# A change to a kernel

A Trainium2 kernel in raw Bass. Each change is traced through the code before it is run; then its result is given, and at the end why.

## The inputs

From the reference program:

~~~python
kernel_name = 'mk_audio_tower_d1_tok_audfeat256_r4_3b5fea'
~~~

The reference program's inputs, by name, type and shape:

~~~text
x: float32 [4, 750, 128]
L0_tok_kernel: float32 [3, 128, 64]
L0_tok_bias: float32 [64]
L0_tok_beta: float32 [64]
L0_tok_moving_mean: float32 [64]
L0_tok_moving_var: float32 [64]
L0_attn_Wqkv: float32 [64, 1536]
L0_attn_bqkv: float32 [1536]
L0_attn_W0: float32 [512, 64]
L0_attn_b0: float32 [64]
L0_ffn_w1s: float32 [255, 64]
L0_ffn_b1s: float32 [255]
L0_ffn_w2s: float32 [255, 64, 64]
L0_ffn_b2s: float32 [255, 64]
~~~

## The kernel

This version passes the check below. Parts that the changes do not touch are left out, as marked.

~~~python
from contextlib import ExitStack
import numpy as np
import concourse.bass as bass
from concourse import mybir
B, NIN, CIN = 4, 750, 128
TAPS, D = 3, 64
N = NIN - TAPS + 1
H = 8
NPAIR = H // 2
DEPTH = 8
NODES = 2 ** DEPTH - 1
LEAVES = 2 ** (DEPTH - 1)
P = 128
NT = -(-N // P)
# ... lines 15 to 21 left out
HALF = 125
KST = [CLASS_AT[c] + HALF * h for c in CLASSES for h in range(2)]
TOKEN0 = [3 * HALF * h + c for c in CLASSES for h in range(2)]
TT = B * NT
XP = 125
XB = NIN // XP
T = B * N
LN_GROUPS = (((0, 0), (0, 1), (0, 2), (1, 1), (1, 2), (1, 3)), ((0, 3), (0, 4), (0, 5), (1, 0), (1, 4), (1, 5)),
# ... lines 30 to 32 left out
PAD = 752
XW = T + 2
LN_GROUPS = (((0, 0), (0, 1), (0, 2), (1, 1), (1, 2), (1, 3)), ((0, 3), (0, 4), (0, 5), (1, 0), (1, 4), (1, 5)),
             tuple((2, t) for t in range(NT)), tuple((3, t) for t in range(NT)))
GROUPS_FOR = {"q": (1, 2, 2, 2), "k": (1, 2, 3, 3), "v": (3, 4, 4, 4)}
G = 32
OVG = 96
STAT = LEAVES * G
SLOTS = STAT + OVG * G
ST_TILES, OV_TILES = STAT // P, OVG * G // P
F_TILES = ST_TILES + OV_TILES
C_ONE, C_H, C_ID = D, D + 1, 2 * D + 1
RW = C_ID + 1
E1 = D + 1
TH = 3 * HALF
BIG = 1 << 20
LN_EPS, BN_EPS = 1e-5, 1e-3
# ... lines 50 to 55 stand in the diff
                                mybir.dt.int32, mybir.dt.uint32)
    ALU = mybir.AluOpType
    ACT = mybir.ActivationFunctionType
    X = mybir.AxisListType.X
    ctx = ExitStack()
    with ctx:
        def sb(name, shape, dt=f32):
            return ctx.enter_context(nc.sbuf_tensor(name, shape, dt))
        def sem(name):
            return ctx.enter_context(nc.semaphore(name))
# ... lines 66 to 72 left out
        wlow = pool_a[:, 0:LOWN * E1]
        xhT = sb("xhT", [P, XW], f16)
# ... lines 75 to 81 left out
        pre = sb("pre", [P, 6144])
# ... lines 83 to 91 stand in the diff
        prod = va[:, 3 * H * D:7 * H * D].rearrange("p (r n) -> p r n", r=4)
# ... lines 93 to 97 left out
        sq = sb("sq", [P, NT, D])
# ... lines 99 to 101 left out
        zrow = sb("zrow", [P, RW])
# ... lines 103 to 105 left out
        bn = sb("bn", [P, 2, D])
# ... lines 107 to 112 left out
        cb = sb("cb", [35, H * D], f16)
# ... lines 114 to 118 left out
        idh = sb("idh", [P, P], f16)
        tri = sb("tri", [P, P], bf16)
        tri_i = sb("tri_i", [P, P], bf16)
# ... lines 122 to 128 stand in the diff
        ln1 = sb("ln1", [P, 2, 4, NT])
# ... lines 130 to 144 stand in the diff
        warm = sb("warm", [1, 1])
# ... lines 146 to 155 left out
        xsT = qk[:].rearrange("p j n -> p (j n)")[:, 0:3 * 512].rearrange("p (r c) -> p r c", r=3)
        NO = 12
        yo = pre[:, 0:NO * D].rearrange("p (r c) -> p r c", r=NO)
        Z = [ctx.enter_context(nc.psum_tensor(f"Z{i}", [P, 1024], f32)) for i in range(4)]
# ... lines 160 to 173 left out
        (s_full, s_fa, s_fd, s_score, s_exp, s_first, s_pf, s_max, s_qc, s_kc, s_lo, s_prod, s_mhi, s_ch, s_cl, s_cb) = [sem(n) for n in (
            "bank_filled", "bank_freed_by_act", "bank_freed_by_dve", "scores", "exps", "first_qk_out", "first_qk", "maxima", "qk_hi_q", "qk_hi_k", "qk_lo", "qk_prod",
            "vw0_hi", "bias_row_hi", "bias_row_lo", "bias_rows")]
# ... lines 177 to 185 left out
        (s_path, s_thr, s_dg, s_vn, s_xt, s_lam, s_goff, s_slot, s_rs2, s_wc) = [sem(n) for n in (
            "path_matrix", "path_thresholds", "new_groups", "group_slots", "slot_terms", "group_leaf", "group_offsets",
            "slots", "ln2_rstd", "w1_columns")]
        (s_b0, s_bnp, s_bn, s_bq8, s_z7, s_zl, s_abs, s_xp, s_xc, s_y, s_yv, s_wy, s_sl, s_yo) = [sem(n) for n in (
            "b0_in", "bn_by_feature", "bn_ready", "q_bias_ready", "w7_zeros", "low_zeros", "gate_abs", "xs_T", "xsT_copied", "y_ready", "y_moved", "weighted", "levels_summed", "rows_out")]
# ... lines 191 to 193 left out
            def link(ins):
                n[0] += 1
                ins.then_inc(s, 1)
                engine.wait_ge(s, n[0])
            return link
# ... lines 199 to 205 stand in the diff
            if 1 <= u <= NU and i < 3:
# ... lines 207 to 234 stand in the diff
            return [whole(f) for f in fills(u, i) if f[0] != "d" or f[2] == 2]
        BY_ACT = ("q", "k", "xb", "xh", "wt", "cb", "w1", "t")
# ... lines 237 to 243 left out
        order, freed = list(FIRST), {}
# ... lines 245 to 254 left out
        def full(f):
            return s_full, number[f] + 1
        def zone(f):
            return E[number[f] % 2]
        def evacuated(kind, w):
            return freed[kind, w, 2] if w >= 2 else (s_first, 2 * w + "qk".index(kind) + 1)
        def xhat_ready(n):
# ... lines 262 to 276 stand in the diff
            xv = x.rearrange("b (p j) c -> p b j c", j=XB)
            def load_x(b):
                sp.dma_start(xin[:, b * XB:(b + 1) * XB, :], xv[:, b]).then_inc(s_xin[b], 16)
            load_x(0)
            sp.wait_ge(s_xin[0], 16)
            load_x(1)
            sp.wait_ge(s_par, 16 * 5)
            sp.dma_start(wst[D:P, :], Wqkv).then_inc(s_w, 16)
# ... lines 285 to 304 left out
            def h_in(b, groups):
                for g in groups:
                    sp.wait_ge(s_hw[g], 16 * len(hrow[g]))
                sp.wait_ge(s_id, 3)
                for t in range(NT):
                    m = min(HALF, CLASS_N[CLASSES[t // 2]] - HALF * (t % 2))
                    r0 = b * N + TOKEN0[t]
                    sp.dma_start(xrow[0:m, b * NT + t, C_H:C_ID], hbuf[r0:r0 + 3 * m - 2:3, :]).then_inc(s_hr[b], 16)
            wv = w2s.rearrange("n d o -> d n o")
            for w in range(NU):
# ... lines 315 to 318 left out
                for half_ in range(2):
# ... lines 320 to 322 left out
                    for a in range(2):
                        src = slice(a * D, (a + 1) * D)
                        sp.dma_start(qst[dst, r, a, 0:N], hl[src, c, 0, half_, 0:N]).then_inc(s_st[r], 16)
                sp.wait_ge(s_lo, 2 * w + 2)
                for half_ in range(2):
                    dst = slice(half_ * D, (half_ + 1) * D)
                    for a in range(2):
                        src = slice(a * D, (a + 1) * D)
                        sp.dma_start(kst[dst, r, :, a, 0:N], hl[src, c, 1, :, 0:N]).then_inc(s_st[r], 16)
# ... lines 332 to 343 stand in the diff
                    sp.dma_start(rows.rearrange("(t p) c -> p t c", p=P),
                                 zrow[:].unsqueeze(1).to_broadcast([P, F_TILES, RW])).then_inc(s_fill, 16)
                if w == 7:
                    sp.dma_start(w7[0:D, :].rearrange("p (n o) -> p n o", o=E1)[:, :, 0:D],
                                 wv[:, LEAVES - 1:, :]).then_inc(s_tab, 16)
                    sp.wait_ge(s_z7, 1)
                    sp.dma_start(w7[D:D + 1, :].rearrange("p (n o) -> p n o", o=E1)[:, :, 0:D],
                                 b2s[LEAVES - 1:, :].unsqueeze(0)).then_inc(s_tab, 16)
            sp.wait_ge(s_score, 2 * NT * NU)
            tv = wlow.rearrange("p (e o) -> p e o", o=E1)[:, :, 0:D]
# ... lines 354 to 360 stand in the diff
                    for i, lv in enumerate(lvs):
                        n = 2 ** lv
                        for r in range(m // n):
                            sp.dma_start(dst[:, r::m // n, i, :], src[:, n - 1:2 * n - 1, :]).then_inc(s_low, 16)
            rv = rows.rearrange("(t p) c -> p t c", p=P)
            sp.wait_ge(s_segs, 16 * TT)
# ... lines 367 to 385 left out
        def _(pool):
# ... lines 387 to 402 left out
            pool.sem_inc(s_bnp, 1)
            gp.memset(ones[:], 1.0)
            gp.memset(zrow[:], 0.0)
            gp.memset(xhT[:, T:XW], 0.0)
# ... lines 407 to 413 stand in the diff
            gp.memset(cb[:], 0.0)
# ... lines 415 to 423 left out
            gp.affine_select(out=tri_i[:], in_=tri[:], compare_op=ALU.is_ge, fill=0.0, base=0,
                             pattern=[[1, P]], channel_multiplier=-1)
            link(gp.affine_select(out=tri[:], in_=tri[:], compare_op=ALU.is_gt, fill=0.0, base=0,
# ... lines 427 to 433 stand in the diff
            def x_lo(b):
                pool.wait_ge(s_hi, b + 1)
                gp.tensor_tensor(xhl[:, b % 2, :, 1, :], xn[:, b % 2], xhl[:, b % 2, :, 0, :],
                                 ALU.subtract).then_inc(s_xhl, 1)
            def rstd1(b):
                pool.wait_ge(s_sum, b + 1)
# ... lines 440 to 446 stand in the diff
                pool.wait_ge(s_hr[b], 16 * NT)
                hv = xrow[0:XP, b * NT:(b + 1) * NT, C_H:C_ID]
                gp.tensor_tensor(hv, hv, b0r[0:XP].unsqueeze(1).to_broadcast([XP, NT, D]), ALU.add).then_inc(s_hb, 1)
# ... lines 450 to 457 left out
            def path_matrix():
                gp.iota(giota[:], pattern=[[1, LEAVES]], base=0, channel_multiplier=0,
                        allow_small_or_imprecise_dtypes=True)
                gp.iota(col[:, c_n1], pattern=[[0, 1]], base=1, channel_multiplier=1, allow_small_or_imprecise_dtypes=True)
                gp.iota(col[:, c_j32], pattern=[[0, 1]], base=0, channel_multiplier=G, allow_small_or_imprecise_dtypes=True)
                gp.iota(col[:, c_jm], pattern=[[0, 1]], base=-1, channel_multiplier=G, allow_small_or_imprecise_dtypes=True)
                link(gp.memset(col[:, c_w], float(LEAVES)))
                for lv in range(1, DEPTH):
                    link(gp.affine_select(out=col[:, c_w], in_=col[:, c_w], compare_op=ALU.is_ge,
                                          fill=float(LEAVES // 2 ** lv), base=2 ** lv - 2, pattern=[[0, 1]],
                                          channel_multiplier=-1))
                link(gp.tensor_tensor(col[:, c_a], col[:, c_n1], col[:, c_w], ALU.mult))
                link(gp.tensor_scalar(col[:, c_a], col[:, c_a], -float(LEAVES), 1.0, ALU.add, ALU.mult))
                link(gp.tensor_scalar(col[:, c_mid], col[:, c_w], 0.5, 0.0, ALU.mult, ALU.add))
                link(gp.tensor_tensor(col[:, c_mid], col[:, c_mid], col[:, c_a], ALU.add))
                link(gp.tensor_tensor(col[:, c_end], col[:, c_w], col[:, c_a], ALU.add))
                for n, (c, f) in enumerate(((c_a, -1.0), (c_mid, 2.0), (c_end, -1.0))):
                    link(gp.tensor_scalar(pth[:, n, :], giota[:], col[:, c], f, ALU.is_ge, ALU.mult))
                link(gp.tensor_tensor(pth[:, 0, :], pth[:, 0, :], pth[:, 1, :], ALU.add))
                link(gp.tensor_tensor(pth[:, 0, :], pth[:, 0, :], pth[:, 2, :], ALU.add))
                link(gp.affine_select(out=pathb[:], in_=pth[:, 0, :], compare_op=ALU.is_ge, fill=0.0, base=LEAVES - 2,
                                      pattern=[[0, LEAVES]], channel_multiplier=-1))
                link(gp.tensor_scalar(pathr[:], pathb[:], 0.5, 1.0, ALU.is_ge, ALU.mult))
                pool.sem_inc(s_path, 1)
            def w1_columns(t, n):
                return t[0:E1].rearrange("p (e o) -> p e o", o=E1)[:, n, D]
            def leaf_columns():
                pool.wait_ge(*freed["w1", 0])
                pool.wait_ge(s_b1, 16)
                link(gp.tensor_copy(w1_columns(w7, slice(0, LEAVES)), w1T[:, LEAVES - 1:NODES]))
                pool.sem_inc(s_wc, 1)
# ... lines 489 to 519 left out
            def add_heads(b, t):
# ... lines 521 to 524 left out
                hv = xrow[0:XP, k, C_H:C_ID]
# ... lines 526 to 529 left out
            def add_pair(w):
                pool.wait_ge(s_wyv, NT * (B - 1) + 2 * (w - LASTB) + 2)
                if w == LASTB:
                    pool.wait_ge(s_hb, B)
                hv = xrow[0:XP, TT - NT:TT, C_H:C_ID]
                pw = pair_prod[0:XP, w % 2]
                link(gp.tensor_tensor(hv, hv, pw[:, :, 0, :], ALU.add))
                gp.tensor_tensor(hv, hv, pw[:, :, 1, :], ALU.add).then_inc(s_hy, 1)
                pool.wait_ge(s_hy, NT * (B - 1) + w - LASTB + 1)
# ... lines 539 to 545 left out
            def ln2_rstd(b):
                pool.wait_ge(s_ss2, b + 1)
                link(gp.tensor_scalar(ln2[:, 2, :], ln2[:, 1, :], 1.0 / D, LN_EPS, ALU.mult, ALU.add))
                link(gp.tensor_tensor(ln2[:, 3, :], ln2[:, 2, :], half[:, 0:NT], ALU.pow))
            def ln2_x(b):
                bt = slice(b * NT, (b + 1) * NT)
                gp.tensor_tensor(xrow[:, bt, 0:D], cent[:, 0],
                                 ln2[:, 3, :].unsqueeze(2).to_broadcast([P, NT, D]), ALU.mult).then_inc(s_xh2, 1)
            def scatter(t, slots, done):
                gp.indirect_dma_start(rows, bass.IndirectOffsetOnAxis(slots[0:XP, t:t + 1].bitcast(u32), 0),
                                      xrow[0:XP, t, :], None, bounds_check=SLOTS - 1,
                                      oob_is_err=False).then_inc(done, 16)
            def own_slots(b):
                if b == 0:
                    pool.wait_ge(s_fill, 16)
                pool.wait_ge(s_slot, b + 1)
                for t in range(b * NT, (b + 1) * NT):
# ... lines 563 to 616 stand in the diff
            groups = pool.value_load(nact[0:1, 0:1], min_val=0, max_val=OVG)
# ... lines 618 to 629 left out
        def _(pe):
            mm = nc.tensor.matmul
            pe.wait_ge(s_id, 1)
            def take(f):
                if number[f] >= 2:
                    pe.wait_ge(*freed[order[number[f] - 2]])
                return zone(f)
            def x_blocks(b, z):
                pe.wait_ge(s_sgn, b + 1)
                xp = z[:, 0:384].bitcast(bf16).rearrange("p (j n) -> p j n", j=XB)
                for j in range(XB):
                    last = nc.tensor.transpose(xp[:, j, 0:XP], sgn[:, b * XB + j, :], idb[0:XP, 0:XP])
# ... lines 642 to 647 stand in the diff
                                  start=(k == 0), stop=(k == TAPS - 1))
                return last
            def xhat_T(g, z):
                pe.wait_ge(s_xhl, g + 1)
                xp = z[:, 0:384].bitcast(f16)
                for j in range(NT):
# ... lines 654 to 669 stand in the diff
                pe.wait_ge(*xhat_ready(GROUPS_FOR[kind][b]))
# ... lines 671 to 719 left out
            def pair_out(w, n):
# ... lines 721 to 723 left out
                for t in range(4 * n, min(4 * n + 4, NT)):
                    r0, g = v_tile(b, t)
                    zt = z[0:XP, t % 4 * P:(t % 4 + 1) * P]
# ... lines 727 to 754 left out
            def leaf_match(b, n):
                z = take(("A", b, n))
                pe.wait_ge(*freed["L", b, n])
                mm(z[:, 0:TH], pathb[:], gT[:, n * TH:(n + 1) * TH], start=True, stop=True).then_inc(s_full, 1)
            def group_prefix(b):
                z = take(("pf", b))
                pe.wait_ge(s_dg, b + 1)
                for n, m in enumerate((tri, tri_i, ones)):
                    mm(z[:, n:n + 1], m[:], db[:, 0:1], start=True, stop=False)
                    last = mm(z[:, n:n + 1], ones[:], db[:, 1:2], start=False, stop=True)
                last.then_inc(s_full, 1)
# ... lines 766 to 773 stand in the diff
                n = 2 * NT * u + i
                z = Z[n % 3]
# ... lines 776 to 825 left out
            pe.wait_ge(s_bn, 1)
            pe.wait_ge(s_wq, 3)
# ... lines 828 to 834 stand in the diff
            pe.wait_ge(s_first, 1)
            for f in FIRST:
# ... lines 837 to 843 left out
            pe.wait_ge(*freed["sl", B - 1])
            mm(Z[3][0:32, 512:512 + OVG], ones[:, 0:32], ind[:], start=True, stop=True).then_inc(s_lam, 1)
            tv = wlow.rearrange("p (e o) -> p e o", o=E1)
# ... lines 847 to 853 stand in the diff
                    pe.wait_ge(s_xc, m - 1)
                for t in range(4):
                    last = nc.tensor.transpose(Z[0][0:D + 1, 512 * (m % 2) + t * P:512 * (m % 2) + (t + 1) * P],
# ... lines 857 to 922 left out
        def _(act):
            sc_ = nc.scalar
# ... lines 925 to 937 left out
            def x_hi(b):
                act.wait_ge(s_xn, b + 1)
                if b >= 2:
                    act.wait_ge(*(full(("xh", b - 2)) if b > 2 else (s_xhp, 1)))
                sc_.copy(xhl[:, b % 2, :, 0, :], xn[:, b % 2]).then_inc(s_hi, 1)
            def xhat_copy(b, z):
                xp = z[:, 0:384].bitcast(f16)
                j = 0
                while j < NT:
                    xb, t = LN_GROUPS[b][j]
# ... lines 948 to 1008 left out
            def exps(u, i):
# ... lines 1010 to 1014 left out
                sc_.activation(z, z, ACT.Exp, bias=nm[0:XP, u % 4, i:i + 1],
                               accum_out=sm[0:XP, u % 4, i:i + 1]).then_inc(s_exp, 1)
            def diag_exp(w):
# ... lines 1018 to 1033 stand in the diff
            x_hi(0)
            act.wait_ge(s_xhp, 1)
            xhat_copy(0, Z[2]).then_inc(s_xhT, 1)
            act.wait_ge(s_bq8, 1)
            first_out("q", 0, Z[3])
            first_out("k", 0, Z[0])
            first_out("q", 1, Z[1])
# ... lines 1041 to 1062 stand in the diff
                if m >= 3:
                    act.wait_ge(s_y, banks(4 * (m - 2)))
                sc_.copy(xsT[0:D + 1, m % 3, :], Z[0][0:D + 1, 512 * (m % 2):512 * (m % 2) + 512]).then_inc(s_xc, 1)
# ... lines 1066 to 1092 left out
        def _(dve):
            v = nc.vector
            link = chain(dve, vs)
            def signs(b):
                dve.wait_ge(s_xin[b], 16)
                v.tensor_scalar(sgn[:, b * XB:(b + 1) * XB, :], xin[:, b * XB:(b + 1) * XB, :], 0.0, 0.5,
                                ALU.is_ge, ALU.subtract).then_inc(s_sgn, 1)
            signs(0)
# ... lines 1101 to 1124 stand in the diff
                v.tensor_copy(hl[:, w % 2, n, 0, 0:N], (q32, k32)[n][:, w % 2, 0:N]).then_inc((s_qc, s_kc)[n], 1)
            def first_lo(kind):
                n = "qk".index(kind)
                dve.wait_ge((s_qc, s_kc)[n], 1)
                v.tensor_tensor(hl[:, 0, n, 1, 0:N], (q32, k32)[n][:, 0, 0:N], hl[:, 0, n, 0, 0:N],
                                ALU.subtract).then_inc(s_lo, 1)
            def normalise(b):
                l = ln1[:, b % 2]
                dve.wait_ge(s_rs, b + 1)
                if b >= 2:
# ... lines 1135 to 1141 stand in the diff
                gs = slice(g * H * D, (g + 1) * H * D)
                v.tensor_tensor(wq[:, 1, gs].rearrange("p (h d) -> p h d", h=H),
                                wst[:, gs].rearrange("p (d h) -> p h d", h=H),
                                wq[:, 0, gs].rearrange("p (h d) -> p h d", h=H), ALU.subtract).then_inc(s_wq, 1)
            dve.wait_ge(s_bq, 32)
            for a in range(2):
                hs = slice(a * D, (a + 1) * D)
# ... lines 1149 to 1165 stand in the diff
                v.tensor_reduce(nm[0:XP, u % 4, i:i + 1], Z[n % 3][0:XP, 0:N], X, ALU.max,
                                negate=True).then_inc(s_max, 1)
            def diag_shift(w):
                dve.wait_ge(s_max, 2 * NT * (w + 1))
                dve.wait_ge(*full(("d", w)))
# ... lines 1171 to 1193 left out
            def weigh_pair(w, n):
# ... lines 1195 to 1199 left out
                ts = slice(4 * n, min(4 * n + 4, NT))
# ... lines 1201 to 1207 left out
            def last_heads(w):
                hv = xrow[0:XP, TT - NT:TT, C_H:C_ID]
# ... lines 1210 to 1216 left out
                v.tensor_tensor(mw[:, 1, gs], zone(("wm", g))[:, 0:H * D], mw[:, 0, gs],
                                ALU.subtract).then_inc(s_fd, 1)
# ... lines 1219 to 1221 left out
            def right_turns(b, n):
                dve.wait_ge(*full(("L", b, n)))
                if b:
                    dve.wait_ge(*full(("A", b - 1, n)))
                v.tensor_scalar(gT[:, n * TH:(n + 1) * TH], zone(("L", b, n))[:, 0:TH], 0.0, None,
                                ALU.is_gt).then_inc(s_fd, 1)
            def leaf_of_token(b, n):
                dve.wait_ge(*full(("A", b, n)))
# ... lines 1230 to 1255 stand in the diff
                z = zone(("pf", b))
                link(v.tensor_scalar(col[:, c_new], z[:, 0:1], float(G), float(STAT + 1), ALU.mult, ALU.add))
                link(v.tensor_copy(col[:, c_end], z[:, 1:2]))
                if b == B - 1:
                    link(v.tensor_copy(nact[:], z[0:1, 2:3]))
# ... lines 1261 to 1283 stand in the diff
                    diag_shift(f[1])
                elif kind == "yt":
# ... lines 1286 to 1313 left out
            def ln2_last_x():
                bt = slice((B - 1) * NT, TT)
                dve.wait_ge(s_rs2, 1)
                v.tensor_tensor(xrow[:, bt, 0:D], cent[:, 0],
                                ln2[:, 3, :].unsqueeze(2).to_broadcast([P, NT, D]), ALU.mult).then_inc(s_xh2, 1)
            for u in range(NU + NPAIR):
                b, ph = u // NPAIR - 1, u % NPAIR
# ... lines 1321 to 1355 stand in the diff
            link(v.tensor_scalar(lamq[:], lamq[:], LEAVES - 1, None, ALU.bitwise_and))
# ... lines 1357 to 1392 left out
def kernel(**inputs):
# ... lines 1394 to 1398 left out
    for name in _INS:
        a = np.ascontiguousarray(inputs[name])
        arrays[f"in_{name}"] = a
        args.append(nc.dram_tensor(f"in_{name}", a.shape, _mybir.dt.from_np(a.dtype), kind="ExternalInput").ap())
# ... lines 1403 to 1408 left out
~~~

## The check

Each version is built for the chip and then run in the instruction-level simulator with its race detector on. The run must end, and the outputs must be finite and agree with the reference within bounds. A version can fail by a data race, a semaphore race, a deadlock, NaN or inf, wrong values, a read of memory that it has not written, or a refusal by the build. The simulator fills memory that was never written with NaN and refuses most reads of bytes that still belong to an earlier tile.

## Change 1, to the kernel above

~~~diff
--- before.py
+++ after.py
@@ -50,6 +50,7 @@
 T03, T45 = 0, 4 * 2 ** 3
 T6 = T45 + 2 * 2 ** 5
 LOWN = T6 + 2 ** 6 + 2
+LOWZ = 2
 LOW = ((T03, (0, 1, 2, 3)), (T45, (4, 5)), (T6, (6,)))
 def tower(nc, x, k_tok, bias, beta, mean, var, Wqkv, bqkv, W0, b0, w1s, b1s, w2s, b2s, rows, hbuf, out):
     f32, f16, bf16, i32, u32 = (mybir.dt.float32, mybir.dt.float16, mybir.dt.bfloat16,
@@ -83,9 +84,8 @@
         xin = pre[0:XP, 0:B * XB * CIN].rearrange("p (j c) -> p j c", c=CIN)
         xT = pre[:, 3072:3072 + B * NIN // 2].bitcast(bf16).rearrange("p (r n) -> p r n", r=B)
         hn = pre[:, 4608:6144].rearrange("p (b t d) -> p b t d", b=B, t=NT)
-        Ct, Xt, T1, T2 = [pre[:, NIN * n:NIN * (n + 1)] for n in range(4)]
         gT = pre[:, 3072:3072 + TH].bitcast(bf16)
-        mT = pre[:, 3072 + TH:3072 + 2 * TH].bitcast(bf16)
+        mT, Ct, Xt = [pre[:, 3072 + TH * n:3072 + TH * (n + 1)].bitcast(f16) for n in (1, 2, 3)]
         mw = va[:, 0:3 * H * D].bitcast(f16).rearrange("p (a n) -> p a n", a=2)
         wst = va[:, 3 * H * D:6 * H * D]
         wvT = va[0:D, 6 * H * D:8 * H * D].rearrange("p (h a c) -> p h a c", h=H, a=2)
@@ -122,7 +122,6 @@
         ones = sb("ones", [P, P], bf16)
         sel = sb("sel", [P, 2])
         valid = sb("valid", [P, NT])
-        dup_out = sb("dup_out", [P, NT])
         nm = sb("nm", [P, 4, 2 * NT])
         sm = sb("sm", [P, 4, 2 * NT])
         at = sb("at", [P, 8, 2 * NT])
@@ -130,15 +129,18 @@
         ln2 = sb("ln2", [P, 4, NT])
         slot = sb("slot", [P, TT], i32)
         slf = sb("slf", [P, NT])
+        beyond = sb("beyond", [P, NT, 3])
+        leaf = sb("leaf", [P, 6])
+        leaf16 = sb("leaf16", [P, 2, 6], f16)
+        one16 = sb("one16", [P, 2], f16)
         ogi = sb("ogi", [P, 2], i32)
         (c_thr, c_jm, c_j32, c_last, c_new, c_cap, c_d0, c_d1, c_cnt, c_grp, c_on, c_dn, c_up, c_end, c_w, c_n1, c_a,
-         c_mid) = [slice(n, n + 1) for n in range(18)]
-        col = sb("col", [P, 18])
+         c_mid, c_new0) = [slice(n, n + 1) for n in range(19)]
+        col = sb("col", [P, 19])
         db = sb("db", [P, 2], bf16)
         pathb = sb("pathb", [P, LEAVES], bf16)
         pathr = sb("pathr", [P, LEAVES], bf16)
         pth = sb("pth", [P, 3, LEAVES])
-        onef = sb("onef", [P, 1])
         giota = sb("giota", [P, LEAVES])
         ind = sb("ind", [P, OVG], bf16)
         gw = sb("gw", [P, 4, DEPTH])
@@ -199,7 +201,7 @@
         NU = B * NPAIR
         AHEAD = 2
         LASTB = NU - NPAIR
-        FIRST = [("xb", 2), ("xb", 3), ("cv", 2)]
+        FIRST = [("xb", 2), ("xb", 3), ("cv", 1)]
         def fills(u, i):
             b, ph = u // NPAIR - 1, u % NPAIR
             f = []
@@ -207,28 +209,32 @@
                 f.append(("d", u - 1, i))
             if u + AHEAD < NU and 3 <= i <= 6:
                 f.append(("q" if i < 5 else "k", u + AHEAD, 2 - i % 2))
-            f += {(0, 1): [("xh", 1)], (0, 2): [("wt", 0)], (0, 7): [("wm", 0)], (0, 8): [("xh", 2)], (0, 9): [("cv", 3)],
-                  (0, 11): [("wt", 1)], (1, 7): [("wm", 1)], (1, 8): [("xh", 3)], (1, 9): [("wt", 2)],
-                  (1, 11): [("wm", 2)], (2, 7): [("cb", 0)], (2, 9): [("w1", 0)]}.get((u, i), [])
+            f += {(0, 2): [("wt", 0)], (0, 8): [("wm", 0)], (0, 10): [("wt", 1)], (1, 1): [("xh", 1)],
+                  (1, 8): [("wm", 1)], (1, 10): [("wt", 2)], (1, 11): [("cv", 2)], (2, 8): [("wm", 2)], (2, 9): [("cb", 0)],
+                  (2, 11): [("cv", 3)], (3, 8): [("xh", 2)], (3, 10): [("w1", 0)], (4, 8): [("xh", 3)]}.get((u, i), [])
             if 0 <= b < B - 1 and ph < 2 and i in (7, 9, 11):
                 f.append(("yt", b, 3 * ph + (i - 7) // 2))
-            if u == NU - 2 and i in (7, 8, 10, 11):
-                f.append(("yp", LASTB + i // 10, (0, 1)[i in (8, 11)]))
-            if u == NU - 1 and i in (7, 9):
-                f.append(("yp", u - 1, (i - 7) // 2))
+            if u == NU - 2:
+                f += {4: [("yp", LASTB, 0)], 6: [("yp", LASTB, 1)], 8: [("yp", LASTB + 1, 0)],
+                      10: [("yp", LASTB + 1, 1)]}.get(i, [])
+            if u == NU - 1:
+                f += {5: [("t", b, 0)], 6: [("t", b, 1)], 7: [("L", b, 0)], 8: [("L", b, 1)], 9: [("yp", u - 1, 0)],
+                      10: [("A", b, 0)], 11: [("yp", u - 1, 1)]}.get(i, [])
             if (u, i) == (7, 11):
                 f.append(("pc", 0))
-            if 0 <= b < B - 1 and ph == 3:
+            if 0 <= b < B - 2 and ph == 3:
                 f += {7: [("t", b, 0)], 8: [("t", b, 1)], 9: [("L", b, 0)], 10: [("L", b, 1)]}.get(i, [])
             if 1 <= b < B - 1:
                 f += {(0, 8): [("A", b - 1, 0)], (0, 10): [("A", b - 1, 1)], (1, 10): [("pf", b - 1)],
                       (2, 9): [("sl", b - 1)]}.get((ph, i), [])
             if b == B - 1:
-                f += {(0, 3): [("A", b - 1, 0)], (0, 4): [("A", b - 1, 1)], (0, 5): [("yp", NU - 1, 0)],
-                      (0, 6): [("yp", NU - 1, 1)], (0, 9): [("pf", b - 1)], (1, 0): [("t", b, 0)], (1, 1): [("t", b, 1)],
+                f += {(0, 0): [("A", b - 1, 1)], (0, 5): [("yp", NU - 1, 0)], (0, 6): [("yp", NU - 1, 1)],
+                      (0, 8): [("pf", b - 1)], (0, 10): [("sl", b - 1)], (1, 0): [("t", b, 0)], (1, 1): [("t", b, 1)],
                       (1, 2): [("L", b, 0)], (1, 3): [("L", b, 1)], (1, 5): [("A", b, 0)], (1, 6): [("A", b, 1)],
-                      (2, 0): [("pf", b)], (2, 1): [("sl", b - 1)], (2, 2): [("sl", b)]}.get((ph, i), [])
+                      (2, 0): [("pf", b)], (2, 2): [("sl", b)]}.get((ph, i), [])
             return f
+        CENTERED = {0: 1, 2: 2, 3: 3}
+        NORMED = {(0, 8): 1, (3, 1): 2, (4, 1): 3}
         def whole(f):
             return f if f[0] != "d" else f[:2]
         def jobs(u, i):
@@ -262,15 +268,6 @@
             return freed["xh", n - 1] if n > 1 else (s_xhT, 1)
         def v_tile(b, t):
             return divmod(2 * T + b * N + TOKEN0[t], 3)
-        def slot_terms(b, eng, ops, link):
-            if b:
-                eng.wait_ge(*full(("sl", b - 1)))
-            link(ops.tensor_scalar(T1, Ct, float(G + 1), col[:, c_d0], ALU.is_ge, ALU.mult))
-            link(ops.tensor_scalar(T2, Ct, col[:, c_cap], col[:, c_d1], ALU.is_ge, ALU.mult))
-            link(ops.tensor_tensor(T1, T1, T2, ALU.add))
-            link(ops.tensor_scalar(T1, T1, col[:, c_jm], 1.0, ALU.add, ALU.mult))
-            link(ops.tensor_tensor(T1, T1, Ct, ALU.add))
-            ops.tensor_tensor(Xt, T1, mT, ALU.mult).then_inc(s_xt, 1)
         block = ctx.enter_context(nc.Block())
         @block.sync
         def _(sp):
@@ -332,12 +329,13 @@
                 if w == 2:
                     h_out(0)
                     h_out(1)
+                if w == 3:
+                    h_in(0, (0, 1))
+                if w == 4:
+                    h_in(1, ())
                     h_out(2)
-                    h_in(0, (0, 1))
-                if w == 3:
-                    h_in(1, ())
+                if w == 6:
                     h_out(3)
-                if w == 4:
                     h_in(2, (2,))
                     h_in(3, (3,))
                 if w == 5:
@@ -354,7 +352,7 @@
             bv = b2s.unsqueeze(0)
             for rows_, src in ((slice(0, D), wv), (slice(D, D + 1), bv)):
                 if src is bv:
-                    sp.wait_ge(s_zl, 1)
+                    sp.wait_ge(s_zl, LOWZ)
                 for e0, lvs in LOW:
                     m = 2 ** lvs[-1]
                     dst = tv[rows_, e0:e0 + m * len(lvs), :].rearrange("p (m s) o -> p m s o", s=len(lvs))
@@ -407,7 +405,8 @@
             gp.memset(col[:], 0.0)
             gp.memset(db[:], 0.0)
             gp.memset(ind[:], 0.0)
-            gp.memset(onef[:], 1.0)
+            gp.memset(one16[:], 1.0)
+            gp.memset(leaf[:], 0.0)
             gp.memset(sel[:], 0.0)
             gp.memset(valid[:], 1.0)
             gp.memset(pick[:], 0.0)
@@ -427,7 +426,7 @@
                                   pattern=[[1, P]], channel_multiplier=-1))
             link(gp.affine_select(out=pick[:], in_=pick[:], compare_op=ALU.not_equal, fill=1.0, base=-32,
                                   pattern=[[-1, 3], [0, P]], channel_multiplier=1))
-            link(gp.tensor_scalar(dup_out[:], valid[:], -float(BIG), float(BIG), ALU.mult, ALU.add))
+            link(gp.tensor_scalar(beyond[:, :, 2], valid[:], -float(BIG), float(BIG), ALU.mult, ALU.add))
             link(gp.memset(zrow[:, C_ID:C_ID + 1].bitcast(i32), BIG))
             link(gp.memset(w1T[D:D + 1, NODES:256], 0.0))
             pool.sem_inc(s_id, 1)
@@ -440,7 +439,6 @@
                 gp.tensor_tensor(ln1[:, b % 2, 3, :], ln1[:, b % 2, 2, :], half[:, 0:NT], ALU.pow).then_inc(s_rs, 1)
             rstd1(0)
             x_lo(0)
-            rstd1(1)
             def h_bias(b):
                 if b == 0:
                     pool.wait_ge(s_b0, 16)
@@ -563,54 +561,53 @@
                     scatter(t, slot, s_segs)
             part_lo("q", 1)
             part_lo("k", 1)
-            x_lo(1)
             qk_prod(0)
             qk_prod(1)
-            rstd1(2)
-            x_lo(2)
             link(gp.memset(xrow[:, :, C_H:C_ID], 0.0))
             pool.sem_inc(s_id, 1)
+            rstd1(1)
             for u in range(NU + NPAIR):
                 b, ph = u // NPAIR - 1, u % NPAIR
-                if u == 1:
-                    rstd1(3)
-                    x_lo(3)
+                if u in (3, 4):
+                    x_lo(u - 1)
+                if 0 <= b < B - 1 and ph == 3:
+                    ln2_rstd(b)
+                    ln2_x(b)
                 if u + AHEAD < NU:
                     qk_lo(u + AHEAD)
+                if u == 0:
+                    x_lo(1)
                 if u == 1:
                     token_numbers()
+                if u == 2:
+                    rstd1(2)
+                    path_matrix()
                 if u == 3:
+                    rstd1(3)
                     h_bias(0)
                     h_bias(1)
+                if u == 4:
+                    leaf_columns()
+                if u == 7:
                     h_bias(2)
                     h_bias(3)
                 if 0 <= b < B - 1 and ph < 2:
                     for t in range(3 * ph, 3 * ph + 3):
                         add_heads(b, t)
+                if u == NU - 2:
+                    add_pair(LASTB)
                 if 0 <= b < B - 1 and ph == 2:
                     ln2_squares(b)
-                    ln2_rstd(b)
-                    ln2_x(b)
-                if u == NU - 2:
-                    add_pair(LASTB)
+                if b >= 1 and ph == 3 and b < B - 1:
+                    own_slots(b - 1)
                 if NU - 2 <= u < NU:
                     add_pair(u - 1)
-                if u == 4:
-                    path_matrix()
-                    leaf_columns()
-                if b >= 1 and ph == 3 and b < B - 1:
-                    own_slots(b - 1)
                 if u == NU:
                     ln2_rstd(B - 1)
                     pool.sem_inc(s_rs2, 1)
-            pool.wait_ge(s_score, 2 * NT * NU)
-            link(gp.memset(wlow[D:P, :], 0.0))
-            pool.sem_inc(s_zl, 1)
-            pool.wait_ge(*full(("d", NU - 1)))
-            link(gp.memset(xsT[D:P], 0.0))
-            pool.sem_inc(s_zl, 1)
+            own_slots(B - 2)
+            pool.wait_ge(s_zl, LOWZ)
             low_columns()
-            own_slots(B - 2)
             own_slots(B - 1)
             outf = out.rearrange("b n o -> (b n) o")
             pool.wait_ge(s_goff, 1)
@@ -642,6 +639,8 @@
                 return last
             def conv(g, z):
                 pe.wait_ge(*(freed["xb", g] if g >= 2 else (s_xtc, 2)))
+                if g == 0:
+                    pe.wait_ge(s_kq, 1)
                 for j, (xb, t) in enumerate(LN_GROUPS[g]):
                     for k in range(TAPS):
                         last = mm(z[:, j * D:(j + 1) * D], xT[:, xb, START[t] + k:START[t] + k + P], kq[:, k, :],
@@ -654,16 +653,14 @@
                     last = nc.tensor.transpose(xp[:, j * P:(j + 1) * P], xhl[:, g % 2, j].rearrange("p a d -> p (a d)"),
                                                idh[:])
                 return last
-            x_blocks(0, Z[0]).then_inc(s_xtp, 1)
-            x_blocks(1, Z[0][:, 512:1024]).then_inc(s_xtp, 1)
-            pe.wait_ge(s_kq, 1)
-            conv(0, Z[1]).then_inc(s_cv, 1)
             pe.wait_ge(s_bnp, 1)
             for n in range(2):
                 last = mm(Z[3][:, 512 + n * D:512 + (n + 1) * D], bnp[:, n:n + 1].to_broadcast([D, P]), idf[0:D, 0:D],
                           start=True, stop=True)
             last.then_inc(s_bnb, 1)
-            conv(1, Z[1][:, 512:1024]).then_inc(s_cv, 1)
+            x_blocks(0, Z[0]).then_inc(s_xtp, 1)
+            x_blocks(1, Z[0][:, 512:1024]).then_inc(s_xtp, 1)
+            conv(0, Z[1]).then_inc(s_cv, 1)
             xhat_T(0, Z[2]).then_inc(s_xhp, 1)
             def project(kind, w, part, z):
                 b, j = divmod(w, NPAIR)
@@ -766,8 +763,12 @@
             def slots(b):
                 z = take(("sl", b))
                 pe.wait_ge(s_xt, b + 1)
+                pe.wait_ge(s_vn, b + 1)
                 for t in range(NT):
-                    last = mm(z[0:XP, t:t + 1], Xt[:, t * HALF:(t + 1) * HALF], onef[:], start=True, stop=True)
+                    zt, ts = z[0:XP, 6 * t:6 * t + 6], slice(t * HALF, (t + 1) * HALF)
+                    for n in range(2):
+                        mm(zt, mT[:, ts], leaf16[:, n], start=(n == 0), stop=False)
+                    last = mm(zt[:, 0:2], Xt[:, ts], one16[:], start=False, stop=True)
                 last.then_inc(s_full, 1)
             def scores(u, i):
                 hd, t = divmod(i, NT)
@@ -828,7 +829,7 @@
             first_project("q", 0, Z[3])
             pe.wait_ge(s_xtc, 2)
             first_project("k", 0, Z[0])
-            pe.wait_ge(s_h, 2)
+            pe.wait_ge(s_h, 1)
             first_project("q", 1, Z[1])
             pe.wait_ge(s_xhT, 1)
             first_project("k", 1, Z[2])
@@ -847,7 +848,7 @@
             pe.wait_ge(s_tab, 16 * 2)
             pe.wait_ge(s_low, 16 * 2 * sum(2 ** (lvs[-1] - lv) for _, lvs in LOW for lv in lvs))
             pe.wait_ge(s_wc, 2)
-            pe.wait_ge(s_zl, 2)
+            pe.wait_ge(s_zl, LOWZ + 1)
             def xs_T(m):
                 pe.wait_ge(s_xsr[m % NX], 16 * (m // NX + 1))
                 if m >= 2:
@@ -1018,16 +1019,22 @@
                 act.wait_ge(s_dd, w + 1)
                 av = at[0:XP, w % 8]
                 sc_.activation(av, av, ACT.Exp).then_inc(s_ex, 1)
+            def table_zeros():
+                act.wait_ge(s_score, 2 * NT * NU)
+                m = LOWN * E1 // LOWZ
+                for n in range(LOWZ):
+                    sc_.copy(wlow[D:P, n * m:(n + 1) * m], zrow[D:P, 0:1].to_broadcast([D, m])).then_inc(s_zl, 1)
+                sc_.copy(xsT[D:P].rearrange("p r c -> p (r c)"), zrow[D:P, 0:1].to_broadcast([D, 1536])).then_inc(s_zl, 1)
             def vw0_hi(g):
                 act.wait_ge(*full(("wm", g)))
                 sc_.copy(mw[:, 0, g * H * D:(g + 1) * H * D], zone(("wm", g))[:, 0:H * D]).then_inc(s_mhi, 1)
+            act.wait_ge(s_bnb, 1)
+            sc_.copy(bn[:].rearrange("p a d -> p (a d)"), Z[3][:, 512:512 + 2 * D]).then_inc(s_bn, 1)
             act.wait_ge(s_xtp, 1)
             x_copy(0, Z[0]).then_inc(s_xtc, 1)
             act.dma_start(wst[0:D, :], Wqkv).then_inc(s_w, 16)
             act.wait_ge(s_xtp, 2)
             x_copy(1, Z[0][:, 512:1024]).then_inc(s_xtc, 1)
-            act.wait_ge(s_bnb, 1)
-            sc_.copy(bn[:].rearrange("p a d -> p (a d)"), Z[3][:, 512:512 + 2 * D]).then_inc(s_bn, 1)
             w_hi(0)
             w_hi(1)
             w_hi(2)
@@ -1041,22 +1048,23 @@
             first_out("k", 1, Z[2])
             take(("xb", 2))
             take(("xb", 3))
-            x_hi(1)
             for u in range(NU + NPAIR):
                 for i in range(2 * NT):
                     if u < NU:
                         exps(u, i)
                     for f in act_takes(u, i):
                         take(f)
-                    if (u, i) in ((0, 7), (1, 7), (1, 11)):
-                        vw0_hi(u + i // 11)
-                    if (u, i) in ((0, 4), (1, 4)):
-                        x_hi(2 + u)
-                    if (u, i) == (2, 9):
+                    if u < 3 and i == 8:
+                        vw0_hi(u)
+                    if (u, i - 1) in NORMED:
+                        x_hi(NORMED[u, i - 1])
+                    if (u, i) == (3, 3):
                         v_bias_low()
                     if 1 <= u <= NU and i == 4:
                         diag_exp(u - 1)
-            act.wait_ge(s_zl, 2)
+                    if (u, i) == (NU, 4):
+                        table_zeros()
+            act.wait_ge(s_zl, LOWZ + 1)
             sc_.activation(warm[:], half[0:1, 0:1], ACT.Gelu)
             def xs_copy(m):
                 act.wait_ge(s_xp, m + 1)
@@ -1101,24 +1109,30 @@
             dve.wait_ge(s_par, 16 * 5)
             v.tensor_scalar(kq[:], kk[:], 0.0, 0.5, ALU.is_ge, ALU.subtract).then_inc(s_kq, 1)
             signs(1)
-            def center(b, z):
-                dve.wait_ge(*(full(("cv", b)) if b >= 2 else (s_cv, b + 1)))
+            def center(b, n, z):
                 hv = hn[:, b]
-                cv = z[:, 0:NT * D].rearrange("p (t d) -> p t d", t=NT)
-                if b == 0:
-                    dve.wait_ge(s_bn, 1)
                 c, l = cent[:, b % 2], ln1[:, b % 2]
-                done = freed["cv", b] if b >= 2 else (s_h, b + 1)
-                v.tensor_tensor(hv, cv, bn[:, 0:1, :].to_broadcast([P, NT, D]), ALU.mult).then_inc(done[0], 1)
-                dve.wait_ge(*done)
-                v.tensor_tensor(hv, hv, bn[:, 1:2, :].to_broadcast([P, NT, D]), ALU.add).then_inc(s_hn, 1)
-                dve.wait_ge(s_hn, b + 1)
-                link(v.tensor_reduce(l[:, 0, :], hv, X, ALU.add))
-                link(v.tensor_scalar(l[:, 0, :], l[:, 0, :], -1.0 / D, None, ALU.mult))
-                link(v.tensor_tensor(c, hv, l[:, 0, :].unsqueeze(2).to_broadcast([P, NT, D]), ALU.add))
-                link(v.tensor_tensor(sq[:], c, c, ALU.mult))
-                link(v.tensor_reduce(l[:, 1, :], sq[:], X, ALU.add))
-                v.tensor_scalar(l[:, 2, :], l[:, 1, :], 1.0 / D, LN_EPS, ALU.mult, ALU.add).then_inc(s_sum, 1)
+                if n == 0:
+                    dve.wait_ge(*(full(("cv", b)) if b else (s_cv, 1)))
+                    if b == 0:
+                        dve.wait_ge(s_bn, 1)
+                    cv = z[:, 0:NT * D].rearrange("p (t d) -> p t d", t=NT)
+                    done = freed["cv", b] if b else (s_h, 1)
+                    v.tensor_tensor(hv, cv, bn[:, 0:1, :].to_broadcast([P, NT, D]), ALU.mult).then_inc(done[0], 1)
+                    dve.wait_ge(*done)
+                elif n == 1:
+                    v.tensor_tensor(hv, hv, bn[:, 1:2, :].to_broadcast([P, NT, D]), ALU.add).then_inc(s_hn, 1)
+                    dve.wait_ge(s_hn, b + 1)
+                elif n == 2:
+                    link(v.tensor_reduce(l[:, 0, :], hv, X, ALU.add))
+                    link(v.tensor_scalar(l[:, 0, :], l[:, 0, :], -1.0 / D, None, ALU.mult))
+                elif n == 3:
+                    link(v.tensor_tensor(c, hv, l[:, 0, :].unsqueeze(2).to_broadcast([P, NT, D]), ALU.add))
+                elif n == 4:
+                    link(v.tensor_tensor(sq[:], c, c, ALU.mult))
+                else:
+                    link(v.tensor_reduce(l[:, 1, :], sq[:], X, ALU.add))
+                    v.tensor_scalar(l[:, 2, :], l[:, 1, :], 1.0 / D, LN_EPS, ALU.mult, ALU.add).then_inc(s_sum, 1)
             def hi_cast(kind, w):
                 n = "qk".index(kind)
                 dve.wait_ge(*evacuated(kind, w))
@@ -1135,7 +1149,8 @@
                     dve.wait_ge(s_xhl, b - 1)
                 v.tensor_tensor(xn[:, b % 2], cent[:, b % 2], l[:, 3, :].unsqueeze(2).to_broadcast([P, NT, D]),
                                 ALU.mult).then_inc(s_xn, 1)
-            center(0, Z[1])
+            for n in range(6):
+                center(0, n, Z[1])
             normalise(0)
             for g in range(3):
                 dve.wait_ge(s_wh, g + 1)
@@ -1149,17 +1164,14 @@
                 ins = v.tensor_copy(bq[hs, :].rearrange("p (g j) -> p g j", g=3), bqn[hs, :, a::2])
             link(ins)
             v.tensor_scalar(bq8[:], bq[:], D ** -0.5, None, ALU.mult).then_inc(s_bq8, 1)
-            center(1, Z[1][:, 512:1024])
             hi_cast("q", 0)
             first_lo("q")
             hi_cast("k", 0)
             first_lo("k")
-            normalise(1)
             signs(2)
             signs(3)
             hi_cast("q", 1)
             hi_cast("k", 1)
-            center(2, zone(("cv", 2)))
             def maxima(u, i):
                 n = 2 * NT * u + i
                 dve.wait_ge(s_score, n + 1)
@@ -1230,26 +1242,32 @@
                 if n == 0:
                     dve.wait_ge(*freed["pc", 0])
                     if b:
-                        dve.wait_ge(s_xt, b)
+                        dve.wait_ge(*full(("sl", b - 1)))
                 v.tensor_scalar(mT[:, n * TH:(n + 1) * TH], zone(("A", b, n))[:, 0:TH], col[:, c_thr], None,
                                 ALU.is_ge).then_inc(s_fd, 1)
-            def leaf_counts(b):
+            def leaf_ranks(b):
                 dve.wait_ge(*freed["A", b, 1])
                 v.memset(mT[:, 2 * HALF - 1:4 * HALF:2 * HALF], 0.0).then_inc(s_mt, 1)
                 dve.wait_ge(s_mt, b + 1)
                 if b:
-                    dve.wait_ge(*full(("sl", b - 1)) if b < B - 1 else (s_xt, b))
-                link(v.tensor_tensor_scan(Ct, ones[:, 0:1].to_broadcast([P, NIN]), mT, col[:, c_cnt], ALU.mult, ALU.add))
-                last = Ct[:, NIN - 1:NIN]
-                link(v.tensor_scalar(ogi[:, 0:1], last, -1.0, float(G - 1), ALU.add, ALU.max))
+                    dve.wait_ge(*full(("sl", b - 1)))
+                link(v.tensor_tensor_scan(Ct, ones[:, 0:1].to_broadcast([P, NIN]), mT, zrow[:, 0:1], ALU.mult, ALU.add))
+            def leaf_counts(b):
+                link(v.tensor_tensor(col[:, c_new0], col[:, c_cnt], Ct[:, NIN - 1:NIN], ALU.add))
+                link(v.tensor_scalar(ogi[:, 0:1], col[:, c_new0], -1.0, float(G - 1), ALU.add, ALU.max))
                 link(v.tensor_scalar(ogi[:, 1:2], ogi[:, 0:1], 5, None, ALU.arith_shift_right))
-                v.tensor_copy(col[:, c_cnt], last)
                 link(v.tensor_copy(col[:, c_on], ogi[:, 1:2]))
                 link(v.tensor_tensor(col[:, c_dn], col[:, c_on], col[:, c_grp], ALU.subtract))
                 v.tensor_copy(db[:, 0:1], col[:, c_dn])
-                v.tensor_scalar(col[:, c_cap], col[:, c_grp], float(G), float(G + 1), ALU.mult, ALU.add)
                 link(v.tensor_copy(db[:, 1:2], col[:, c_grp]))
                 dve.sem_inc(s_dg, 1)
+            def rank_of_token(b):
+                v.tensor_tensor(Xt, Ct, mT, ALU.mult).then_inc(s_xt, 1)
+                v.tensor_scalar(col[:, c_cap], col[:, c_grp], float(G), float(G + 1), ALU.mult, ALU.add)
+                v.tensor_tensor(leaf[:, 1:2], col[:, c_jm], col[:, c_cnt], ALU.add)
+                link(v.tensor_scalar(leaf[:, 2:3], col[:, c_cnt], -1.0, float(G + 1), ALU.mult, ALU.add))
+                v.tensor_tensor(leaf[:, 3:4], col[:, c_cap], col[:, c_cnt], ALU.subtract)
+                v.tensor_copy(col[:, c_cnt], col[:, c_new0])
                 link(v.tensor_copy(col[:, c_grp], col[:, c_on]))
             def group_slots(b):
                 dve.wait_ge(*full(("pf", b)))
@@ -1261,23 +1279,30 @@
                 dve.sem_inc(s_fd, 1)
                 v.scalar_tensor_tensor(ind[:], giota[:, 0:OVG], col[:, c_end], ind[:], ALU.is_ge, ALU.add)
                 link(v.tensor_tensor(col[:, c_new], col[:, c_new], col[:, c_cap], ALU.subtract))
-                v.tensor_tensor(col[:, c_d0], col[:, c_last], col[:, c_j32], ALU.subtract)
-                link(v.tensor_tensor(col[:, c_d1], col[:, c_new], col[:, c_last], ALU.subtract))
-                dve.sem_inc(s_vn, 1)
-                link(v.tensor_scalar(col[:, c_up], col[:, c_dn], 0.0, col[:, c_d1], ALU.is_gt, ALU.mult))
+                v.tensor_tensor(leaf[:, 4:5], col[:, c_last], col[:, c_j32], ALU.subtract)
+                link(v.tensor_tensor(leaf[:, 5:6], col[:, c_new], col[:, c_last], ALU.subtract))
+                if b:
+                    dve.wait_ge(*full(("sl", b - 1)))
+                link(v.tensor_copy(leaf16[:, 0, :], leaf[:]))
+                v.tensor_tensor(leaf16[:, 1, :], leaf[:], leaf16[:, 0, :], ALU.subtract).then_inc(s_vn, 1)
+                link(v.tensor_scalar(col[:, c_up], col[:, c_dn], 0.0, leaf[:, 5:6], ALU.is_gt, ALU.mult))
                 link(v.tensor_tensor(col[:, c_last], col[:, c_last], col[:, c_up], ALU.add))
             def slots(b):
                 bt = slice(b * NT, (b + 1) * NT)
                 dve.wait_ge(*full(("sl", b)))
-                if b:
-                    dve.wait_ge(s_slot, b)
-                v.tensor_tensor(slf[0:XP], zone(("sl", b))[0:XP, 0:NT], dup_out[0:XP], ALU.add).then_inc(s_fd, 1)
+                z = zone(("sl", b))[0:XP, 0:6 * NT].rearrange("p (t c) -> p t c", c=6)
+                e = beyond[0:XP, :, 0:2]
+                link(v.tensor_copy(slf[0:XP], z[:, :, 0]))
+                link(v.tensor_tensor(e, slf[0:XP].unsqueeze(2).to_broadcast([XP, NT, 2]), z[:, :, 2:4], ALU.is_ge))
+                link(v.tensor_tensor(e, e, z[:, :, 4:6], ALU.mult))
+                link(v.tensor_reduce(slf[0:XP], beyond[0:XP], X, ALU.add))
+                v.tensor_tensor(slf[0:XP], slf[0:XP], z[:, :, 1], ALU.add).then_inc(s_fd, 1)
                 dve.wait_ge(*freed["sl", b])
                 v.tensor_copy(slot[0:XP, bt], slf[0:XP]).then_inc(s_slot, 1)
             def take(f):
                 kind = f[0]
                 if kind == "cv":
-                    center(f[1], zone(f))
+                    center(f[1], 0, zone(f))
                 elif kind == "wm":
                     vw0_lo(f[1])
                 elif kind == "d":
@@ -1321,35 +1346,44 @@
                 for i in range(2 * NT):
                     if u < NU:
                         maxima(u, i)
+                    if u == 0 and i == 0:
+                        center(1, 0, zone(("cv", 1)))
                     for f in dve_takes(u, i):
                         take(f)
-                    if (u, i) in ((0, 2), (1, 3)):
-                        normalise(2 + u)
-                    if (u, i) == (2, 9):
+                    if u in CENTERED and 1 <= i < 6:
+                        center(CENTERED[u], i, None)
+                    if (u, i) in NORMED:
+                        normalise(NORMED[u, i])
+                    if (u, i) == (3, 2):
                         dve.wait_ge(s_ch, 1)
                         v.tensor_tensor(c32[:, 1, :], c32[:, 0, :], cb[0:3, :], ALU.subtract).then_inc(s_cl, 1)
-                    if 1 <= u <= NU and i == 5:
+                    if 1 <= u <= NU and i == (7 if u < NU else 5):
                         diag_weights(u - 1)
-                    if 1 <= b < B - 1 and ph == 2 and i == 6:
-                        slot_terms(b - 1, dve, v, link)
-                    if u == NU and i == 11:
-                        slot_terms(B - 2, dve, v, link)
-                    if 0 <= b < B - 1 and ph == 2 and i == 4:
+                    if 0 <= b < B - 1 and (ph, i) == (2, 9):
                         ln2_sums(b)
-                    if 0 <= b < B - 1 and ph == 2 and i == 9:
+                    if 0 <= b < B - 1 and (ph, i) == (3, 1):
                         ln2_sumsq(b)
-                    if 1 <= b < B - 1 and ph == 1 and i == 1:
+                    if 1 <= b < B - 1 and (ph, i) == (1, 1):
+                        leaf_ranks(b - 1)
+                    if 1 <= b < B - 1 and (ph, i) == (1, 3):
                         leaf_counts(b - 1)
+                    if 1 <= b < B - 1 and (ph, i) == (1, 5):
+                        rank_of_token(b - 1)
+                    if (u, i) == (NU, 3):
+                        leaf_ranks(B - 2)
+                    if (u, i) == (NU, 4):
+                        leaf_counts(B - 2)
                     if u == NU and i == 8:
                         last_heads(NU - 1)
                         ln2_sums(B - 1)
                         ln2_last()
-                        leaf_counts(B - 2)
+                        rank_of_token(B - 2)
+                    if u == NU and i == 9:
                         ln2_last_x()
                     if u == NU + 1 and i == 8:
+                        leaf_ranks(B - 1)
                         leaf_counts(B - 1)
-                    if u == NU + 2 and i == 1:
-                        slot_terms(B - 1, dve, v, link)
+                        rank_of_token(B - 1)
             dve.wait_ge(s_lam, 1)
             lz = Z[3][0:1, 512:512 + OVG]
             link(v.tensor_copy(lamq[:], lz))
~~~

### Trace

1. Hunks in order.
   - LOWZ=2 is added.
   - Ct and Xt move within `pre`; mT becomes f16, and Ct and Xt shrink from f32 to f16.
   - dup_out and onef go; beyond, leaf, leaf16, one16 and c_new0 come.
   - FIRST and the `fills` table are retimed; CENTERED and NORMED are new.
   - `slot_terms` is removed.
   - SP's h_out/h_in move, and SP's zero wait becomes LOWZ.
   - Pool: new memsets; the loop order of rstd1, x_lo, ln2, path_matrix and own_slots changes; zeroing leaves Pool.
   - PE: bnb goes first, conv(1) moves to FIRST, slots(b) becomes three matmuls per tile, s_h drops to 1, s_zl becomes LOWZ+1.
   - ACT: bn copy first, `table_zeros`, x_hi retimed.
   - DVE: center split in six, leaf_counts split in three, new slots arithmetic.

2. Space in `pre`. TH=375 words. gT is 3072–3447, mT –3822, Ct –4197, Xt –4572; hn starts at 4608. Each holds 750 16-bit elements, so `Ct[:, NIN-1:NIN]` is its last element. These bytes alias xT (3072–4572), which conv(3) reads at (2,11). The first gT write is right_turns(0,0), from the fill at (7,9). DVE has by then passed `full(("cv", 3))` in center(3,0). No overlap in time.

3. Slot arithmetic. The old value was jm + C + (C≥33)·d0 + (C≥cap)·d1 with C = cnt+rank. The new scan starts from `zrow[:, 0:1]` (zero; only C_ID is set to BIG), so Ct ≤ 750, exact in f16. Column 0 is rank, column 1 jm+cnt+rank, columns 2 and 3 33−cnt and cap−cnt, columns 4 and 5 d0 and d1. The comparisons agree. Entries are integers of a few thousand; leaf16 holds a rounded part plus remainder, so the sum is exact.
   A padded token (249, 499) has mT=0: 0≥0 gives 1, times 0, plus BIG from beyond column 2. Values hold.

4. PSUM groups. `mm(zt, ..., start=(n == 0))` clears bits over the bank and overwrites 6 columns, n=1 adds, then Xt adds to columns 0:2. The next tile's start clears bits but not tile t's data, as the Trainium skill states on the PSUM page, and tile t is finished. That page also gives `last_mm` no effect on hardware, so there ending the group on only two columns leaves columns 2:6 readable.

5. Operands of the new DVE slots: each tensor_tensor reads one PSUM tensor (z) and one SBUF tensor. The steps are linked, and `.then_inc(s_fd, 1)` sits on the last PSUM read. The removed `wait_ge(s_slot, b)` guarded slf; many linked DVE instructions now lie between slots(b−1) and slots(b).

6. Reuse of mT, Xt and leaf16, which PE slots(b−1) reads. leaf_of_token waits `full(("sl", b - 1))`, leaf_ranks does too before Ct, and group_slots does before leaf16. Do these deadlock? sl0 is at (10,9), before A1 at (12,8). sl1 is at (14,9), before A2 at (15,10). sl2 is at (16,10), before A3 at (17,5) and pf3 at (18,0). Every wait points backwards. PE slots waits both s_xt and the new s_vn, covering Xt, mT and leaf16.

7. Is rank_of_token(2) late? It stands at DVE (16,8), after that step's takes, while `(0, 8): [("pf", b - 1)]` is filled at (16,8). If dve_takes(16,8) returned that job, group_slots(2) would use the old c_cap and leaf columns. The definition is left out.
   Printed evidence: cv2 is filled at (1,11) and center stages run at i=1..5 of u=2, leaving i=0 for stage 0. The old code filled pf(3) at (18,0) and ran slot_terms(3) at (18,1), after the takes. Both suit a DVE take one step after the fill, which puts group_slots(2) at (16,9), after rank_of_token. The order then holds, but this is inference, so a residual doubt stays.

8. "d" interleaving. xh1 at (1,1) and A(2,1) at (16,0) now fall between the three parts of a d fill. `jobs` counts d only at `f[2] == 2`. If the left-out numbering follows jobs, xh1 precedes d, matching the order of completed fills; the lines are not printed. Zones still alternate.

9. LN schedule. center(1) ends at (0,5); Pool rstd1(1) before the loop waits s_sum 2; normalise(1) is at (0,8), ACT x_hi(1) at (0,9), Pool x_lo(1) after qk_lo(2), whose hi casts come from fills at (0,3..6); PE xh1 is at (1,1). q/k of batch 1 (w=4, from u=2) need two groups: present.
   Group 2: center by (2,5), rstd1(2) at Pool u=2, normalise (3,1), x_hi (3,2), x_lo(2) first in Pool u=3, xh2 (3,8); v of batch 0 from (4,7) needs 3 groups. Group 3: rstd1(3) after qk_lo(5), normalise (4,1), xh3 (4,8), before batch 1's v at u=8. No cycle.

10. hbuf path. SP at w=3 does h_in(0), at w=4 h_in(1), which Pool h_bias(0), h_bias(1) at u=3 wait for; SP w=4 needs only qk_lo(4) from Pool u=2. h_out(3) at w=6 needs center(3,1) at (3,1). h_bias(2), h_bias(3) at u=7 follow. Consistent.

11. Prologue. q 1 in Z[1] needs only s_h 1, since conv(1) left Z[1] for zone E[0]. conv(0) keeps its s_kq wait inside conv. bn is copied before the first project reuses Z[3], behind `pe.wait_ge(s_bn, 1)`.

12. Zeros. LOWN=162, 162·65=10530, halves of 5265: all covered. ACT waits s_score; for xsT the lost wait on full d(15) is supplied by diag_exp(15), earlier in the same step, through s_dd after diag_shift. SP and Pool wait 2, PE and ACT wait 3; increments come from ACT alone, in its FIFO order.

13. Tail of LN2: ln2_sums (14,9), squares in Pool u=14 after add_pair(12), sumsq (15,1), ln2_rstd(2) first in Pool u=15, t(2) at (15,5). add_pair(13) needs the yp fills at (14,8) and (14,10). Each producer comes earlier.

14. rank_of_token: c_cap is written unlinked, but a linked instruction stands before leaf column 3 reads it. The c_cnt copy follows the read of c_cnt on the same FIFO queue, and no read of new data lacks a link. The f16 scan output is the one builder question; its rule is unknown and the values are exact.

15. Forecast: a pass. The riskiest access is PE slots reading leaf16, mT and Xt, closed by `pe.wait_ge(s_vn, b + 1)` with s_xt; the main residual risk is wrong values, should the unprinted take timing in step 7 differ.

Verdict before the run: it passes the check (chance of passing: 73 in 100).

### Result

The version failed with a data race.

~~~text
RaceCondition: Single-core race (core 0)
READ(xhT) without proper synchronization with prior op WRITE(xhT) which is Activation instruction #141, but this READ is only synchronized with Activation instructions through #139.
Prior Instruction I-8779 : ACT TensorCopy wait:S[bank_filled]>=41 out=[dt.float16@xhT_set+2244:[[2994, 128], [1, 620]]] in=[dt.float16@Z3_set:[[2048, 128], [1, 620]]] 
Current Instruction I-2092 :  PE Matmult wait:S[bank_freed_by_act]>=24 out=[dt.float32@Z3_set+512:[[1024, 125], [1, 512]]] in=[dt.float16@va_set:[[12032, 128], [1, 512]], dt.float16@xhT_set+2120:[[2994, 128], [1, 125]]] start_tensor_calc=True stop_tensor_calc=False tile_size=(128, 128) tile_position=(0, 0) 
~~~

## Trying a fix

The PE matmul reads xhT columns 2120-2244; ACT instruction #141 writes 620 columns from 2244, and PE is ordered only through ACT #139. In `v_tile`, batch 0's token 376 gives (5984+376)/3 = row 2120, weight group 0. Its 125th row, for a padded token, is 2244 = 3·748, which belongs to LN group 3. `GROUPS_FOR` gives batch 0's v only three groups. The change moved `("xh", 3)` from (1,8) to (4,8), after `("yt", 0, 0)` at (4,7), and so exposed that short count. This repair takes four groups there and the copy before the first v job. Raising the count alone would likely deadlock at (4,7). The change's own pattern for group 1 fits: normalise at step 8, `x_lo` after `qk_lo`, transpose at step 1 of the next unit.

~~~diff
--- before.py
+++ after.py
@@ -35,5 +35,5 @@
 LN_GROUPS = (((0, 0), (0, 1), (0, 2), (1, 1), (1, 2), (1, 3)), ((0, 3), (0, 4), (0, 5), (1, 0), (1, 4), (1, 5)),
              tuple((2, t) for t in range(NT)), tuple((3, t) for t in range(NT)))
-GROUPS_FOR = {"q": (1, 2, 2, 2), "k": (1, 2, 3, 3), "v": (3, 4, 4, 4)}
+GROUPS_FOR = {"q": (1, 2, 2, 2), "k": (1, 2, 3, 3), "v": (4, 4, 4, 4)}
 G = 32
 OVG = 96
@@ -212,5 +212,5 @@
             f += {(0, 2): [("wt", 0)], (0, 8): [("wm", 0)], (0, 10): [("wt", 1)], (1, 1): [("xh", 1)],
                   (1, 8): [("wm", 1)], (1, 10): [("wt", 2)], (1, 11): [("cv", 2)], (2, 8): [("wm", 2)], (2, 9): [("cb", 0)],
-                  (2, 11): [("cv", 3)], (3, 8): [("xh", 2)], (3, 10): [("w1", 0)], (4, 8): [("xh", 3)]}.get((u, i), [])
+                  (2, 11): [("cv", 3)], (3, 8): [("xh", 2)], (3, 10): [("w1", 0)], (4, 1): [("xh", 3)]}.get((u, i), [])
             if 0 <= b < B - 1 and ph < 2 and i in (7, 9, 11):
                 f.append(("yt", b, 3 * ph + (i - 7) // 2))
@@ -235,5 +235,5 @@
             return f
         CENTERED = {0: 1, 2: 2, 3: 3}
-        NORMED = {(0, 8): 1, (3, 1): 2, (4, 1): 3}
+        NORMED = {(0, 8): 1, (3, 1): 2, (3, 8): 3}
         def whole(f):
             return f if f[0] != "d" else f[:2]
@@ -569,6 +569,7 @@
             for u in range(NU + NPAIR):
                 b, ph = u // NPAIR - 1, u % NPAIR
-                if u in (3, 4):
-                    x_lo(u - 1)
+                if u == 3:
+                    x_lo(2)
+                    rstd1(3)
                 if 0 <= b < B - 1 and ph == 3:
                     ln2_rstd(b)
@@ -584,5 +585,5 @@
                     path_matrix()
                 if u == 3:
-                    rstd1(3)
+                    x_lo(3)
                     h_bias(0)
                     h_bias(1)
~~~

Batch 0's v jobs now wait for the group 3 copy, which covers column 2244. DVE sums group 3 at (3,5), Pool's `rstd1(3)` follows before `qk_lo(5)`, then come normalise (3,8), `x_hi` (3,9), `x_lo(3)` and the transpose at (4,1), six steps before the wait. The fill keeps its free neighbour order, as in unit 1. Left-out waits in `qk_lo` could still form a cycle, and the later group-slot timing is untested, so a second fault may appear. Chance of passing: 71 in 100.

The patched version failed with a data race.

~~~text
RaceCondition: Single-core race (core 0)
WRITE(col) without proper synchronization with prior op READ(col) which is DVE instruction #226, but this WRITE is only synchronized with DVE instructions through #225.
Prior Instruction I-10306 : DVE TensorTensor wait:S[vector_step]>=37 out=[dt.float32@leaf_set+3:[[6, 128], [1, 1]]] in=[dt.float32@col_set+5:[[19, 128], [1, 1]], dt.float32@col_set+8:[[19, 128], [1, 1]]] op=AluOpType.subtract 
Current Instruction I-10307 : DVE TensorCopy out=[dt.float32@col_set+8:[[19, 128], [1, 1]]] in=[dt.float32@col_set+18:[[19, 128], [1, 1]]] 
~~~

### A second try, on top of the first

The xhT race no longer shows; another fault that it hid now does. DVE instruction #226 reads `col` columns 5 and 8, `c_cap` and `c_cnt`, for leaf column 3. The next instruction copies column 18, `c_new0`, over column 8 while synchronized only through #225, the linked leaf column 2. DVE queue order alone does not satisfy the detector for this write after a read, contrary to step 14. In `rank_of_token` the leaf column 3 subtraction is unlinked, so nothing waits before the overwrite. The repair must complete that read first, and linking the subtraction does so. In the other printed new DVE code, `center`, `leaf_ranks`, `leaf_counts`, `group_slots` and `slots`, a linked or awaited instruction stands between each read and the overwrite of its operand.

~~~diff
--- before.py
+++ after.py
@@ -1268,5 +1268,5 @@
                 v.tensor_tensor(leaf[:, 1:2], col[:, c_jm], col[:, c_cnt], ALU.add)
                 link(v.tensor_scalar(leaf[:, 2:3], col[:, c_cnt], -1.0, float(G + 1), ALU.mult, ALU.add))
-                v.tensor_tensor(leaf[:, 3:4], col[:, c_cap], col[:, c_cnt], ALU.subtract)
+                link(v.tensor_tensor(leaf[:, 3:4], col[:, c_cap], col[:, c_cnt], ALU.subtract))
                 v.tensor_copy(col[:, c_cnt], col[:, c_new0])
                 link(v.tensor_copy(col[:, c_grp], col[:, c_on]))
~~~

The link makes DVE wait for the subtraction, and with it for every earlier `c_cnt` reader, before the copy overwrites column 8. The chain counts itself, so no other wait number moves, and a self-wait on a finished producer adds no deadlock. What remains is later code not yet known to have run clean: `group_slots` for batch 2 against `rank_of_token` at (16,8), the matmul group in PE `slots`, the slot arithmetic and `table_zeros`. Chance of passing: 75 in 100.

The patched version passed the check.

The run confirms the two mends together; neither schedule hunk nor the raised count was run alone, and the patched version was not run on a chip. The patch cures both faults. It gives up part of the late placing of group 3, and v tiles of batch 0 that stay below column 2244 now wait too. How those jobs use the count rests on left-out lines.

## Why change 1 failed

PE must wait for ACT's write of every column it reads, padding included: the message shows it, and the Trainium skill's overview calls unsynchronised access a real hazard. The early fill had protected these lines. By the second message, a DVE read must be covered by a wait or an explicit drain before a later DVE instruction overwrites its operand; the old `c_cnt` copy followed linked readers. That message reports a missing order; no run here shows that a chip would give leaf column 3 a wrong value. On a chip a stale column would feed only output row 124, a padded token that `mT` zeroes and BIG drops; some consumers are left out.

The trace in hindsight. Step 9 went wrong: "v of batch 0 from (4,7) needs 3 groups" repeats the constant in `GROUPS_FOR` without running `v_tile`. T, N, XP, `TOKEN0` and `v_tile` are printed. The class order follows too: the memset of `mT` clears 249 and 499, so the two 249-token classes come first, and tile t=1 starts at row 2120. Step 9 noted "xh3 (4,8), before batch 1's v at u=8" and never set it beside batch 0's tiles at (4,7), (4,9) and (4,11).

Step 8 noted that zones alternate; it did not ask which fill the take of ("yt", 0, 1) waits for. Two fills back stands ("yt", 0, 0), not ("xh", 3).

Step 14 also went wrong. It let the copy to `c_cnt` rest on FIFO order, and the second run refused exactly that. Its other claim, "no read of new data lacks a link", is not refuted: the linked copy to `c_grp` already stood between the write of `leaf[:, 3:4]` and the `leaf16` copy that reads it. Checking only for reads of new data leaves out overwrites of data still being read.

The doubt in step 7 about the take timing of `group_slots(2)` did not come true: the patched version passed.

To carry over. When a producer is moved later, compute all the indices that each reader touches, padding included, and compare them with what its wait covers; a group count in a table may have held only because the producer ran early. When a step is split, check each overwrite for a last read covered by a wait or an explicit drain, on the same engine too.
